# A change to a kernel

A Trainium2 kernel in raw Bass. Each change is traced through the code before it is run; then its result is given, and at the end why.

## The inputs

From the reference program:

~~~python
kernel_name = 'mk_macaron_d2_jaxref_r8_fcd4b0'
~~~

The reference program's inputs, by name, type and shape:

~~~text
L0_attn_x: float32 [16, 256, 128]
L0_attn_Wq: float32 [256, 128]
L0_attn_bq: float32 [256]
L0_attn_Wk: float32 [256, 128]
L0_attn_bk: float32 [256]
L0_attn_Wv: float32 [128, 128]
L0_attn_bv: float32 [128]
L0_attn_Wo: float32 [128, 128]
L0_attn_bo: float32 [128]
L0_attn_head_norm_w: float32 [16, 8]
L0_attn_lq1: float32 [16, 8]
L0_attn_lk1: float32 [16, 8]
L0_attn_lq2: float32 [16, 8]
L0_attn_lk2: float32 [16, 8]
L0_ffn_router_w: float32 [8, 128]
L0_ffn_experts_bias: float32 [8]
L0_ffn_w1: float32 [8, 128, 256]
L0_ffn_w3: float32 [8, 128, 256]
L0_ffn_w2: float32 [8, 256, 128]
L0_ffn_sw1: float32 [1, 128, 256]
L0_ffn_sw3: float32 [1, 128, 256]
L0_ffn_sw2: float32 [1, 256, 128]
L1_attn_q_w: float32 [128, 128]
L1_attn_k_w: float32 [128, 128]
L1_attn_v_w: float32 [128, 128]
L1_attn_o_w: float32 [128, 128]
L1_attn_cs_w1: float32 [32, 128]
L1_attn_cs_b1: float32 [32]
L1_attn_cs_w2: float32 [16, 32]
L1_attn_cs_b2: float32 [16]
L1_attn_decay_params: float32 [16, 8]
L1_ffn_ln_gamma: float32 [128]
L1_ffn_ln_beta: float32 [128]
L1_ffn_fc1_q: int32 [128, 512]
L1_ffn_fc1_scales: float32 [1, 512]
L1_ffn_fc1_bias: float32 [512]
L1_ffn_fc2_q: int32 [512, 128]
L1_ffn_fc2_scales: float32 [4, 128]
L1_ffn_fc2_bias: float32 [128]
~~~

## The kernel

This version passes the check below. Parts that the changes do not touch are left out, as marked.

~~~python
from contextlib import ExitStack
import numpy as np
import concourse.bass as bass
from concourse import mybir
F32 = mybir.dt.float32
F32R = mybir.dt.float32r
F16 = mybir.dt.float16
BF16 = mybir.dt.bfloat16
I32 = mybir.dt.int32
ALU = mybir.AluOpType
ACT = mybir.ActivationFunctionType
AX = mybir.AxisListType
P = 128
TG = 4
GN = TG * P
LN_EPS = 1e-5
REGION = 4096 + 256
PAD = 16
SLOT = 256
SLOTS = 39
# ... lines 21 to 27 stand in the diff
class Counted:
    def __init__(self, engine, sem):
        self.engine, self.sem, self.n = engine, sem, 0
# ... lines 31 to 35 left out
class Names:
# ... lines 37 to 43 left out
    def sem(self, name):
        sem = self.nc.alloc_semaphore(f"{self.prefix}_{name}")
        self.sems.append(sem)
        return sem
    def sb(self, name, shape, dt):
        return self.ctx.enter_context(self.nc.sbuf_tensor(f"{self.prefix}_{name}", shape, dt))
    def ps(self, name, shape, dt):
        return self.ctx.enter_context(self.nc.psum_tensor(f"{self.prefix}_{name}", shape, dt))
# ... lines 52 to 58 left out
        self.engine, self.sem, self.per_round = engine, sem, per_round
    def begin(self, g):
        self.g, self.k = g, 0
    def __call__(self, instruction, apart=None):
# ... lines 63 to 74 left out
        D, E = w["router_T"].shape
        NE, H = E + 1, w["w1"].shape[2]
        NC = H // P
        nm = Names(nc, ctx, "exp")
# ... lines 79 to 86 left out
        self.earlier = nm.sb("earlier", [P, P], F16)
# ... lines 88 to 101 left out
        self.before = nm.sb("before", [P, P], F32)
# ... lines 103 to 112 left out
        w, E = self.w, self.region.shape[1]
# ... lines 114 to 121 left out
def sorted_moe(nc, tag, x, ident, neghalf, made, ew, first_layer, fetched_here, x_in=None, later=None, deq=None, ahead=0, fetch=None, begin=None):
    w = ew.w
    E = ew.router_hi.shape[1]
    NE = E + 1
    H = ew.up_hi.shape[3]
    NC = H // P
    NT = x.shape[1] - TG
    NG = NT // TG
    TB = 2 * TG
    BATCHES = [(ahead, NG)] if ahead else [(0, 1), (1, 2)] + [(g, g + 2) for g in range(2, NG, 2)]
    assert ahead in (0, NG - 1)
    NB = len(BATCHES)
    J = SLOT // P
    XR, HR, YR = 8, 4, 4
# ... lines 136 to 144 stand in the diff
    items = halves[:lead]
    for s in range(SLOTS):
        items.append(("slot", s))
        if (s + 1) % apart == 0 and (s + 1) // apart <= between:
            items += halves[lead + (s + 1) // apart - 1:][:1]
    items += halves[lead + between:]
    NI = len(items)
    at = {item: i for i, item in enumerate(items)}
    def shared_upto(i):
        return sum(kind == "shared" for kind, _ in items[:i + 1])
    def next_slot(i):
        kind, n = items[i]
        if kind == "slot":
            return n + 1 if n + 1 < SLOTS else None
        return 0 if i + 1 == at["slot", 0] else None
# ... lines 160 to 171 left out
    with ExitStack() as ctx:
        nm = Names(nc, ctx, tag)
        if first_layer:
# ... lines 175 to 211 left out
        before = nm.sb("before", [P, E], F32)
# ... lines 213 to 223 left out
        expert_tab = nm.sb("expert_tab", [P, SLOTS], I32)
        own_region = nm.sb("own_region", [P, SLOTS], F32)
        place = nm.sb("place", [P, 2, J], F32)
        dest = nm.sb("dest", [P, SLOTS, J], I32)
        xg = nm.sb("xg", [P, XR, J, ROW], F16)
        xgT = nm.sb("xgT", [P, 2, 2, SLOT], F16)
# ... lines 230 to 233 left out
        y_sb = nm.sb("y_sb", [P, YR, J, P], F32)
        if fetched_here:
            yg = fetch.yg if fetch else nm.sb("yg", [P, YG, TG, 2, P], F32)
        if deq:
            w1 = nm.sb("w1", list(deq.hi1.shape), F32)
            w1g = nm.sb("w1g", list(deq.hi1.shape), F32)
        t_ps = nm.ps("t_ps", [P, 2, 2 * GN], F16)
        g_ps = nm.ps("g_ps", [P, 2, 512], F32)
        u_ps = nm.ps("u_ps", [P, 2, 512], F32)
        o_ps = nm.ps("o_ps", [P, 2, 512], F32)
        small = t_ps[:, 0].bitcast(F32) if ahead else o_ps[:, 1]
        r_ps = small[:, 0:NT * E].rearrange("p (t e) -> p t e", e=E)
        c_ps = small[:, NT * E:NT * E + 2 * (TB + 1) * E].rearrange("p (b t e) -> p b t e", b=2, e=E)
        b_ps = small[:, 512 - 8:512]
        up_in = [nm.sem(f"up_in{e}") for e in range(NE)]
        down_in = nm.sem("down_in")
        up_hi_done = nm.sem("up_hi_done")
        up_split = nm.sem("up_split")
        last_up_split = nm.sem("last_up_split")
        down_hi_done = nm.sem("down_hi_done")
# ... lines 254 to 268 left out
        rows_ready = nm.sem("rows_ready")
        scattered = nm.sem("scattered")
        scattered_first = nm.sem("scattered_first")
        gap_ready = nm.sem("gap_ready")
        tgap_ready = nm.sem("tgap_ready")
        tables_ready = nm.sem("tables_ready")
# ... lines 275 to 298 left out
        s_hi = nm.sem("s_hi")
        s_lo = nm.sem("s_lo")
        s_done = nm.sem("s_done")
        s_added = nm.sem("s_added")
        w1_ready = nm.sem("w1_ready")
        deq_own = nm.sem("deq_own")
        bias1_in_psum = nm.sem("bias1_in_psum")
        bias1_ready = nm.sem("bias1_ready")
        block = ctx.enter_context(nc.Block())
        @block.sync
        def _(sp):
            if begin:
                begin.load(sp)
            if first_layer:
                for e in [E] + list(range(E)):
                    w1, w3 = (w["sw1"][0], w["sw3"][0]) if e == E else (w["w1"][e], w["w3"][e])
                    sp.dma_start(up[:, e, 0, :], w1).then_inc(up_in[e], 16)
                    sp.dma_start(up[:, e, 1, :], w3).then_inc(up_in[e], 16)
                sp.dma_start(down[:, 0:E], w["w2"].rearrange("e (c p) d -> p e c d", p=P)).then_inc(down_in, 16)
                sp.dma_start(down[:, E], w["sw2"][0].rearrange("(c p) d -> p c d", p=P)).then_inc(down_in, 16)
            if later:
                later.load(sp)
            if first_layer:
                sp.wait_ge(zeroed, 2)
                spare = ew.xs[E * REGION:E * REGION + P * PAD]
                sp.dma_start(spare.rearrange("(p r) d -> p (r d)", p=P), ew.zeros[:]).then_inc(spare_in, 16)
            def fetch_rows(s):
                row = sp.value_load(row_tab[0:1, s:s + 1], min_val=0, max_val=E * REGION + P * PAD - SLOT)
# ... lines 327 to 330 left out
                sp.dma_start(xg[:, s % XR], ew.xs[bass.ds(row, SLOT)].rearrange("(j p) d -> p j d", p=P)).then_inc(row_in[s % XR], 16)
            def store_rows(s):
                sp.wait_ge(y_ready, s + 1)
                sp.dma_start(ew.y_slots[s * SLOT:(s + 1) * SLOT].rearrange("(j p) d -> p j d", p=P), y_sb[:, s % YR]).then_inc(y_stored[s % YR], 16)
            if first_layer:
                sp.wait_ge(scattered_first, 2 * FULL_GROUPS * TG * 16)
                sp.wait_ge(tables_ready, 1)
                n_stored = 0
                for s in range(SLOTS):
                    if s == FULL:
                        for n in range(n_stored, FULL - 5):
                            store_rows(n)
                        n_stored = FULL - 5
                        sp.wait_ge(scattered, (2 * (NG - FULL_GROUPS) * TG + 2) * 16)
                        sp.wait_ge(spare_in, 16)
                        sp.wait_ge(tables_ready, 2)
# ... lines 347 to 349 left out
                        n_stored += 1
                for n in range(n_stored, SLOTS):
                    store_rows(n)
# ... lines 353 to 361 stand in the diff
            if fetched_here:
                for t in range(TG):
                    sp.dma_start(yg[:, 0, t], ew.results[:, t]).then_inc(tile_in[t], 16)
# ... lines 365 to 372 left out
        def _(pool):
# ... lines 374 to 377 left out
            def scatter(g):
                if g >= ahead:
                    batch = next(b for b in range(NB) if BATCHES[b][0] <= g < BATCHES[b][1])
                    pool.wait_ge(rows_ready, batch + 1)
                    pool.wait_ge(xn_lo, g - ahead + 1)
                for t in range(g * TG, (g + 1) * TG):
                    for k in range(2):
# ... lines 385 to 391 stand in the diff
                    nc.gpsimd.tensor_tensor(ew.up_lo[:, e], up[:, e], ew.up_hi[:, e], ALU.subtract).then_inc(last_up_split, 1)
            def pads():
                pool.wait_ge(pads_ready, 1)
                for k, unit in enumerate((PAD, 1)):
                    nc.gpsimd.indirect_dma_start(
                        out=ew.xs.rearrange("(n r) d -> n (r d)", r=unit),
                        out_offset=bass.IndirectOffsetOnAxis(ap=pad_rows[:, k:k + 1], axis=0),
                        in_=ew.zeros[:, 0:unit * ROW], in_offset=None).then_inc(scattered, 16)
            def send(s):
                pool.wait_ge(dest_ready, s + 1)
                pool.wait_ge(y_ready, s + 1)
                for j in range(J):
# ... lines 404 to 406 left out
            if first_layer:
# ... lines 408 to 427 left out
        def _(a):
# ... lines 429 to 472 left out
            def keep_y(s):
                i = at["slot", s]
                a.wait_ge(y_in_psum, i + 1)
                if s >= YR:
                    a.wait_ge(y_stored[s % YR], 16 * (1 if first_layer else J) * (s // YR))
                nc.scalar.activation(y_sb[:, s % YR].rearrange("p j d -> p (j d)"), o_ps[:, i % 2, 0:J * P], ACT.Copy).then_inc(y_ready, 1)
# ... lines 479 to 522 left out
        def _(dve):
# ... lines 524 to 541 left out
            def low(g):
                dve.wait_ge(xn_hi, g - ahead + 1)
                rows_of = xh_of(g)
                nc.vector.tensor_tensor(rows_of[:, :, P:2 * P], xn[:, g % 2], rows_of[:, :, 0:P], ALU.subtract).then_inc(xn_lo, 1)
# ... lines 546 to 553 left out
            def route(b):
# ... lines 555 to 561 left out
                nc.vector.tensor_tensor(gap[:, tiles], top[:, 0, 0:n], top[:, 1, 0:n], ALU.subtract).then_inc(gap_ready, 1)
# ... lines 563 to 565 left out
            def place_rows(b):
# ... lines 567 to 571 left out
                with nc.allow_low_precision(reason="whole numbers below 2**24"):
                    nc.vector.tensor_reduce(rows[:, :, tiles], placed[:, :, 0:n], op=ALU.add, axis=AX.X).then_inc(rows_ready, 1)
# ... lines 574 to 589 left out
            def fill_tables(slots, part):
# ... lines 591 to 594 left out
                if part == 1:
                    with nc.allow_low_precision(reason="whole numbers below 2**24"):
                        nc.vector.tensor_reduce(expert_tab[:, slots], passed[:, 0:n], op=ALU.add, axis=AX.X)
# ... lines 598 to 601 left out
            def make_full_tables():
                nslots = NT * P // SLOT
                step(nc.vector.tensor_tensor(n_of[:], run[:], ew.region[:], ALU.subtract))
                step(nc.vector.tensor_tensor(filled[:], n_of[:].unsqueeze(2).broadcast_to([P, E, nslots]),
                                             ew.slot_row[:, 1:nslots + 1].unsqueeze(1).broadcast_to([P, E, nslots]), ALU.is_ge))
                step(nc.vector.tensor_reduce(slots_of[:], filled[:], op=ALU.add, axis=AX.X))
                step(nc.vector.tensor_scalar(slots_of[:], slots_of[:], float(SLOT), None, ALU.mult))
                nc.vector.tensor_scalar(jump[:], slots_of[:], -1.0, float(REGION), ALU.mult, ALU.add)
                step(nc.vector.tensor_tensor_scan(upto[:], all_one[:], slots_of[:], 0.0, ALU.mult, ALU.add))
                step(nc.vector.tensor_tensor(before[:], upto[:], slots_of[:], ALU.subtract))
                nc.vector.tensor_scalar(taken[:, 0:E], upto[:], float(FULL * SLOT), None, ALU.min)
# ... lines 613 to 620 stand in the diff
                rest_of = slice(FULL, SLOTS)
                if part == 0:
                    step(nc.vector.tensor_tensor(n_of[:], run[:], ew.region[:], ALU.subtract))
                    if FULL:
                        step(nc.vector.tensor_tensor(n_of[:], n_of[:], taken[:, 0:E], ALU.subtract))
                    step(nc.vector.tensor_tensor(filled[:], n_of[:].unsqueeze(2).broadcast_to([P, E, nslots]),
                                                 ew.slot_row[:, 0:nslots].unsqueeze(1).broadcast_to([P, E, nslots]), ALU.is_gt))
                if part == 1:
                    step(nc.vector.tensor_reduce(slots_of[:], filled[:], op=ALU.add, axis=AX.X))
                    step(nc.vector.tensor_scalar(slots_of[:], slots_of[:], float(SLOT), None, ALU.mult))
                    step(nc.vector.tensor_scalar(jump[:], slots_of[:], -1.0, float(REGION), ALU.mult, ALU.add))
                if part == 2:
                    if FULL:
                        step(nc.vector.tensor_tensor(jump[:], jump[:], taken[:, 1:E + 1], ALU.add))
                        step(nc.vector.tensor_tensor(jump[:], jump[:], taken[:, 0:E], ALU.subtract))
                    step(nc.vector.tensor_tensor_scan(upto[:], all_one[:], slots_of[:], 0.0, ALU.mult, ALU.add))
                if part in (3, 4, 5):
                    fill_tables(rest_of, part - 3)
# ... lines 639 to 646 stand in the diff
                    step(nc.vector.tensor_tensor(shift_a[:], before[:], ew.region[:], ALU.subtract))
                    nc.vector.tensor_copy(bounds[:, 0], ew.region[:])
                    step(nc.vector.tensor_tensor(bounds[:, 1], ew.region[:], taken[:, 0:E], ALU.add))
                if part == 1:
                    step(nc.vector.tensor_tensor(shift_b[:], upto[:], slots_of[:], ALU.subtract))
                    step(nc.vector.tensor_tensor(shift_b[:], shift_b[:], bounds[:, 1], ALU.subtract))
                    step(nc.vector.tensor_scalar(shift_b[:], shift_b[:], float(FULL * SLOT), None, ALU.add))
                if part == 2:
                    nc.vector.tensor_tensor(jumps[:, 1], shift_b[:], shift_a[:], ALU.subtract)
                    nc.vector.tensor_copy(jumps[:, 0, 0:1], shift_a[:, 0:1])
                    step(nc.vector.tensor_tensor(jumps[:, 0, 1:], shift_a[:, 1:], shift_b[:, 0:E - 1], ALU.subtract))
            def find_places(part):
                flat = rows[:].rearrange("p k t -> p (k t)")
                if part == 0:
                    step(nc.vector.tensor_tensor(beyond[:], flat.unsqueeze(2).broadcast_to([P, 2 * NT, 2 * E]),
                                                 bounds[:].rearrange("p k e -> p (k e)").unsqueeze(1).broadcast_to([P, 2 * NT, 2 * E]), ALU.is_ge))
                if part == 1:
                    step(nc.vector.tensor_tensor(beyond[:], beyond[:], jumps[:].rearrange("p k e -> p (k e)").unsqueeze(1).broadcast_to(
                        [P, 2 * NT, 2 * E]), ALU.mult))
# ... lines 666 to 672 left out
            def split_low(e, n):
                dve.wait_ge(up_hi_done, n + 1)
                nc.vector.tensor_tensor(ew.up_lo[:, e], up[:, e], ew.up_hi[:, e], ALU.subtract).then_inc(up_split, 1)
            def split_down(part):
# ... lines 677 to 681 left out
                nc.vector.tensor_tensor(ew.down_lo[:, part], down[:, part], ew.down_hi[:, part], ALU.subtract).then_inc(down_split, 1)
# ... lines 683 to 690 left out
            def shared_low(g):
                for c in range(NC):
# ... lines 693 to 695 left out
                        dve.wait_ge(s_done, (n - HR) // NC + 1)
                    nc.vector.tensor_tensor(h_lo[:, n % HR], h[:, c], h_hi[:, n % HR], ALU.subtract).then_inc(s_lo, 1)
            def shared_add(g):
# ... lines 699 to 730 stand in the diff
                    dve.wait_ge(u_ready, at["slot", s - 2] + 1)
                nc.vector.tensor_copy(xgT[:, s % 2].rearrange("p a n -> p (a n)"), t_ps[:, s % 2, 0:2 * SLOT]).then_inc(gT_ready, 1)
            def address(s):
                words = xg[:, s % XR, :, 2 * P:].bitcast(F32)
                step(nc.vector.scalar_tensor_tensor(place[:, s % 2], words[:, :, 0], own_region[:, s:s + 1], words[:, :, 1],
                                                    ALU.not_equal, ALU.add))
                nc.vector.tensor_tensor(dest[:, s], place[:, s % 2], ew.own_row[:, s], ALU.min).then_inc(dest_ready, 1)
            def item_low(i):
# ... lines 739 to 741 left out
                nc.vector.tensor_tensor(h_lo[:, i % HR], h[:, i % 2], h_hi[:, i % HR], ALU.subtract).then_inc(lo_ready, 1)
            def item_h(i):
                dve.wait_ge(act_ready, i + 1)
                dve.wait_ge(u_ready, i + 1)
                nc.vector.tensor_tensor(h[:, i % 2], act[:, i % 2], u_ps[:, i % 2], ALU.mult).then_inc(h_ready, 1)
            def item_add(i):
                k = items[i][1]
                dve.wait_ge(y_in_psum, i + 1)
                xs = x[:, k * J:(k + 1) * J].rearrange("p t d -> p (t d)")
                nc.vector.scalar_tensor_tensor(xs, o_ps[:, i % 2, 0:J * P], 0.5, xs, ALU.mult, ALU.add).then_inc(s_added, 1)
            def item(i):
                s = next_slot(i)
                if s is not None:
                    keep_gT(s)
                    if not first_layer:
                        address(s)
                if i >= 1:
                    item_low(i - 1)
                if i >= 3 and items[i - 3][0] == "shared":
                    item_add(i - 3)
                item_h(i)
# ... lines 763 to 769 left out
            nc.vector.memset(either[:], 0.0)
            if first_layer:
                nc.vector.memset(ew.ones[:], 1.0)
# ... lines 773 to 779 stand in the diff
                place_rows(0)
                item(1)
# ... lines 782 to 791 stand in the diff
                shift_of(0)
                if first_layer:
                    dve.wait_ge(ew.consts_in, ew.CONSTS)
# ... lines 795 to 797 left out
            if first_layer:
# ... lines 799 to 805 left out
                nc.vector.tensor_tensor(ew.router_lo[:], ew.router[:], ew.router_hi[:], ALU.subtract).then_inc(router_split, 1)
# ... lines 807 to 812 left out
            order = [E] + list(range(E - POOL_SPLITS)) if first_layer else []
            for g in range(0 if ahead else NG + 3):
# ... lines 815 to 820 left out
                    route(b)
                    place_rows(b)
                if 0 <= g - 2 < NG:
# ... lines 824 to 829 stand in the diff
                    shared_add(g - 3)
                if g + 3 < NG:
                    shift_of(g + 3)
                if order and (g == 0 or g >= 3):
                    split_low(order.pop(0), max(g - 2, 0))
                if first_layer and g == 1:
                    split_down(slice(E, NE))
                if first_layer and g == NG + 1:
# ... lines 838 to 846 stand in the diff
                    make_tables(i - 4)
                if first_layer and 10 <= i <= 12:
                    prepare_places(i - 10)
                if first_layer and i in PLACES_AT:
                    find_places(PLACES_AT.index(i))
                item(i)
            item_low(NI - 1)
            for i in range(NI, NI + 3):
                if items[i - 3][0] == "shared":
# ... lines 856 to 858 left out
            dve.wait_ge(s_added, shared_upto(NI) if ahead else NG)
# ... lines 860 to 884 left out
        def _(pe):
# ... lines 886 to 894 left out
            def router_product(g):
                pe.wait_ge(xT_ready, g - ahead + 1)
                if g > ahead:
                    pe.wait_ge(rows_ready, sum(end <= g for _, end in BATCHES))
                for t in range(TG):
                    cols = slice(t * P, (t + 1) * P)
                    out = r_ps[:, g * TG + t]
                    parts = [(0, ew.router_hi), (0, ew.router_lo), (1, ew.router_hi)]
# ... lines 903 to 905 left out
            def ranks(b):
# ... lines 907 to 909 left out
                if b >= 2:
                    pe.wait_ge(rows_ready, b - 1)
# ... lines 912 to 917 left out
            def shared_up(g):
                for c in range(NC):
                    n = g * NC + c
                    for which, ps, done in ((0, g_ps, s_g), (1, u_ps, s_u)):
                        if n >= 2:
                            pe.wait_ge(s_act if which == 0 else s_h, n - 1)
                        cols = slice(c * P, (c + 1) * P)
# ... lines 925 to 927 left out
            def shared_down(g):
# ... lines 929 to 931 left out
                for t in range(TG):
                    n = 0
                    cols = slice(t * P, (t + 1) * P)
# ... lines 935 to 951 left out
            def expert_of(s):
                if FULL and s == FULL:
                    pe.wait_ge(tables_ready, 2)
# ... lines 955 to 970 left out
            def half_up(k):
                i = at["shared", k]
                g, rows_of = k * J // TG, slice(k * SLOT % GN, k * SLOT % GN + SLOT)
                for which, ps, done in ((0, g_ps, g_ready), (1, u_ps, u_ready)):
                    if i >= 2:
                        pe.wait_ge(act_ready if which == 0 else h_ready, i - 1)
                    for c in range(NC):
                        for n, (wt, part) in enumerate(((ew.up_hi, 0), (ew.up_hi, 1), (ew.up_lo, 0))):
                            last = nc.tensor.matmul(ps[:, i % 2, c * SLOT:(c + 1) * SLOT], wt[:, E, which, c * P:(c + 1) * P],
# ... lines 980 to 986 left out
                    else:
                        pe.wait_ge(s_added, shared_upto(i - 2))
            def half_down(k):
                i = at["shared", k]
                pe.wait_ge(lo_ready, i + 1)
                bank_read(i)
                for j in range(J):
                    n = 0
                    for c in range(NC):
                        cols = slice(c * SLOT + j * P, c * SLOT + (j + 1) * P)
                        for hp, wp in ((h_hi, ew.down_hi), (h_hi, ew.down_lo), (h_lo, ew.down_hi)):
                            last = nc.tensor.matmul(o_ps[:, i % 2, j * P:(j + 1) * P], hp[:, i % HR, cols], wp[:, E, c],
# ... lines 999 to 1001 left out
            def expert_down(s):
                e = experts.pop(s)
                i = at["slot", s]
                pe.wait_ge(lo_ready, i + 1)
                bank_read(i)
                for j in range(J):
                    n = 0
                    for c in range(NC):
                        cols = slice(c * SLOT + j * P, c * SLOT + (j + 1) * P)
                        for hp, wp in ((h_hi, ew.down_hi), (h_hi, ew.down_lo), (h_lo, ew.down_hi)):
                            rhs = wp[:, bass.ds(e, 1), c].rearrange("p a d -> p (a d)")
                            last = nc.tensor.matmul(o_ps[:, i % 2, j * P:(j + 1) * P], hp[:, i % HR, cols], rhs,
# ... lines 1014 to 1016 left out
            pe.wait_ge(router_split, 1) if first_layer else None
            if not ahead:
                transpose_x(0)
            for g in range(0 if ahead else NG + 3):
# ... lines 1021 to 1031 left out
                if 1 <= g <= NG:
                    if first_layer and g == 1:
                        pe.wait_ge(up_split, 1)
                    shared_up(g - 1)
            if first_layer:
# ... lines 1037 to 1045 left out
            def item_down(i):
                kind, n = items[i]
                if kind == "slot":
                    expert_down(n)
                else:
                    half_down(n)
            def bias_product():
                pe.wait_ge(w1_ready, 1)
                for c in range(deq.NC):
                    last = nc.tensor.matmul(b_ps[:, c:c + 1], w1[:, c * P:(c + 1) * P], later.cols[:, 1:2], start=True, stop=True)
                last.then_inc(bias1_in_psum, 1)
            if not ahead:
                pe.wait_ge(s_added, NG)
                pe.wait_ge(tables_ready, 1)
                expert_of(0)
                transpose_rows(0)
            for i in range(NI):
                if ahead and i == 1:
# ... lines 1064 to 1076 stand in the diff
                if ahead and i == 2:
                    ranks(0)
                if i >= 2:
                    item_down(i - 2)
            item_down(NI - 2)
            item_down(NI - 1)
# ... lines 1083 to 1085 left out
        nm = Names(nc, ctx, "fetched")
# ... lines 1087 to 1090 left out
class DiffWeights:
    def __init__(self, nc, ctx, w):
        self.w = w
        nm = Names(nc, ctx, "later")
# ... lines 1095 to 1118 left out
class LastWeights:
    def __init__(self, nc, ctx, w):
# ... lines 1121 to 1123 left out
        nm = Names(nc, ctx, "last")
        self.q1 = nm.sb("q1", [P, F], I32)
        self.q2 = nm.sb("q2", [P, F // P, P], I32)
        self.s1 = nm.sb("s1", [P, F], F32)
        self.s2 = nm.sb("s2", [P, F // P, P], F32)
        self.cols = nm.sb("cols", [P, 2 + F // P], F32)
        self.bias2 = nm.sb("bias2", [P, P], F32)
# ... lines 1131 to 1136 left out
        self.ffn_in = nm.sem("ffn_in")
        self.lin_in = nm.sem("lin_in")
    def load(self, sp):
        w = self.w
        sp.dma_start(self.q1[:], w["fc1_q"]).then_inc(self.ffn_in, 16)
        sp.dma_start(self.s1[:], w["fc1_scales"].broadcast_to(self.s1.shape)).then_inc(self.ffn_in, 16)
        sp.dma_start(self.q2[:], w["fc2_q"].rearrange("(c p) d -> p c d", p=P)).then_inc(self.ffn_in, 16)
        sp.dma_start(self.s2[:], w["fc2_scales"].unsqueeze(0).broadcast_to(self.s2.shape)).then_inc(self.ffn_in, 16)
        sp.dma_start(self.cols[:], w["ffn1_cols"]).then_inc(self.ffn_in, 16)
        sp.dma_start(self.bias2[:], w["fc2_bias"].broadcast_to([P, P])).then_inc(self.ffn_in, 16)
# ... lines 1147 to 1153 left out
    FFN_LOADS, LIN_LOADS = 6 * 16, 7 * 16
# ... lines 1155 to 1157 left out
        nm = Names(nc, ctx, "deq")
        self.NC = F // P
        self.hi1 = nm.sb("fc1_hi", [P, F], F16)
        self.lo1 = nm.sb("fc1_lo", [P, F], F16)
        self.w2 = nm.sb("w2", [P, self.NC, P], F32)
        self.bias1 = nm.sb("bias1", [P, self.NC], F32)
        self.bias2 = later.bias2
        self.bias2_parts = nm.sb("bias2_parts", [P, P], BF16)
        self.share = nm.sb("share", [P, P], BF16)
        self.left = nm.sb("left", [P, 2, P], F32)
class NextNorm:
    def __init__(self, nc, ctx, tiles, done):
        nm = Names(nc, ctx, "next")
# ... lines 1171 to 1181 left out
def quantized_ffn(nc, tag, x, ident, neghalf, made, w, out_tiles=None, stored=None, ew=None, fetch=None, following=None):
    NC = w.NC
    NG = x.shape[1] // TG - 1
    with ExitStack() as ctx:
        nm = Names(nc, ctx, tag)
# ... lines 1187 to 1269 left out
        def _(a):
# ... lines 1271 to 1275 left out
            def silu(g, c):
# ... lines 1277 to 1279 left out
                nc.scalar.activation(y[:, g % 2, c], y_ps[:, c], ACT.Silu, bias=w.bias1[:, c:c + 1]).then_inc(y_ready, 1)
# ... lines 1281 to 1297 left out
        def _(dve):
# ... lines 1299 to 1339 left out
            def low(g):
                dve.wait_ge(hT_hi_ready, g + 1)
                nc.vector.tensor_tensor(hT_lo[:, g % 2], t_ps[:], hT_hi[:, g % 2], ALU.subtract).then_inc(hT_ready, 1)
# ... lines 1343 to 1407 left out
        def _(pe):
# ... lines 1409 to 1415 left out
            def up(g, c):
# ... lines 1417 to 1420 left out
                parts = [(w.hi1, hT_hi), (w.hi1, hT_lo), (w.lo1, hT_hi)]
# ... lines 1422 to 1424 left out
            def down(g):
# ... lines 1426 to 1431 left out
                for t in range(TG):
                    cols = slice(t * P, (t + 1) * P)
# ... lines 1434 to 1446 left out
def diff_attention(nc, tag, x, ident, neghalf, made, later, ew, routed):
# ... lines 1448 to 1450 left out
    S = 2 * P
# ... lines 1452 to 1461 left out
    KB = 64
# ... lines 1463 to 1478 left out
    with ExitStack() as ctx:
        nm = Names(nc, ctx, tag)
# ... lines 1481 to 1628 left out
        rows_ready = nm.sem("rows_ready")
        scattered = [nm.sem(f"scattered{i}") for i in range(2)]
# ... lines 1631 to 1664 left out
        def _(sp):
# ... lines 1666 to 1716 left out
            if routed:
                for i in range(2):
                    sp.wait_ge(scattered[i], len(range(i, routed - 1, 2)) * 2 * TG * 16)
        @block.gpsimd
        def _(pool):
# ... lines 1722 to 1769 left out
            def scatter(g, i):
                if i == 0:
                    pool.wait_ge(rows_ready, g + 1)
                    pool.wait_ge(n_lo, g + 1)
                t, k = divmod(i, 2)
                nc.gpsimd.indirect_dma_start(
                    out=ew.xs, out_offset=bass.IndirectOffsetOnAxis(ap=ew.rows[:, k, g * TG + t:g * TG + t + 1], axis=0),
                    in_=ew.xh[:, g % 2, t], in_offset=None).then_inc(scattered[g % 2], 16)
            def turn(A, B, C, D, par):
                norms, routes, places, sends = groups(D)
                for u in range(STEPS):
# ... lines 1781 to 1783 left out
                    if A is not None:
                        if u in (12, 13):
                            j = u - 12
                            pool.wait_ge(pack_hi, A * 4 + 1 + j)
                            nc.gpsimd.tensor_tensor(q_pack[:, j, :, HD:2 * HD], rot[:, j, 0:MAPS],
                                                    q_pack[:, j, :, 0:HD], ALU.subtract).then_inc(pack_lo_q, 1)
                        if u in (16, 17):
                            j = u - 16
                            pool.wait_ge(pack_hi, A * 4 + 3 + j)
                            nc.gpsimd.tensor_tensor(k_pack[:, j, :, 2 * HD:3 * HD], rot[:, j, MAPS:],
                                                    k_pack[:, j, :, 0:HD], ALU.subtract).then_inc(pack_lo_k, 1)
# ... lines 1795 to 1824 left out
        def _(a):
# ... lines 1826 to 1851 left out
            def turn(A, B, C, D, par):
                norms, routes, places, sends = groups(D)
                for u in range(STEPS):
# ... lines 1855 to 1869 left out
                    if norms is not None:
                        if u in NORMALISE_AT:
                            normalise(norms, NORMALISE_AT[u])
                        if u == 18:
                            a.wait_ge(n_xn_ready, len(NORMALISE_AT) * (norms + 1))
                            if norms >= 2:
                                a.wait_ge(scattered[norms % 2], norms // 2 * 2 * TG * 16)
# ... lines 1877 to 1936 left out
        def _(dve):
# ... lines 1938 to 1951 left out
            dve.wait_ge(later.diff_in, later.DIFF_LOADS)
            share = o[:, 0].rearrange("p h d -> p (h d)")
            nc.vector.memset(share, 1.0 / P).then_inc(share_ready, 1)
            def fold_bias():
# ... lines 1956 to 1963 left out
                nc.vector.tensor_tensor(wqkv_lo[:], folded, wqkv_hi[:], ALU.subtract).then_inc(prepared, 1)
# ... lines 1965 to 1970 left out
            def prepare_packs():
                nc.vector.tensor_copy(ident_h[:], ident[:]).then_inc(prepared, 1)
                dve.wait_ge(v_zeroed, 1)
                for rows, at in ((slice(0, KB), HD), (slice(KB, P), 3 * HD)):
                    nc.vector.memset(v[rows, :, :, :, at:at + 1].rearrange("p a b c d -> p (a b c) d"), 1.0).then_inc(packs_ready, 1)
# ... lines 1976 to 2036 left out
            def norm_part(g, u):
# ... lines 2038 to 2052 left out
                if u == 19:
                    dve.wait_ge(n_hi, g + 1)
                    nc.vector.tensor_copy(n_words[:, g % 2, :, 1], ew.pair_row[:, g * TG:(g + 1) * TG])
                    nc.vector.tensor_tensor(ew.xh[:, g % 2, :, P:2 * P], n_xn[:], ew.xh[:, g % 2, :, 0:P], ALU.subtract).then_inc(n_lo, 1)
# ... lines 2057 to 2094 left out
            def number_rows(g):
                own.settle()
                with nc.allow_low_precision(reason="whole numbers below 2**24"):
                    nc.vector.tensor_reduce(ew.rows[:, :, g * TG:(g + 1) * TG], placed[:], op=ALU.add, axis=AX.X).then_inc(rows_ready, 1)
# ... lines 2099 to 2145 left out
            def turn(A, B, C, D, par):
                norms, routes, places, sends = groups(D)
                for u in range(STEPS):
# ... lines 2149 to 2172 left out
                    if A is not None:
# ... lines 2174 to 2181 left out
                        if u == 3:
                            dve.wait_ge(xT_hi_ready, A + 1)
                            nc.vector.scalar_tensor_tensor(xT_lo[:], m_ps[:, 0, 0:S], 1.0, xT_hi[:],
                                                           ALU.add, ALU.subtract).then_inc(xT_ready, 1)
# ... lines 2186 to 2216 left out
        def _(pe):
# ... lines 2218 to 2238 left out
            def scores_T(C, e):
# ... lines 2240 to 2250 left out
                cols = out[:, 0:len(equal) * wd].rearrange("p (n q) -> p n q", q=wd)[:, :, 0:KB]
# ... lines 2252 to 2285 left out
            def router_product(g):
                pe.wait_ge(n_xT_ready, g + 1)
                for t in range(TG):
                    cols = slice(t * P, (t + 1) * P)
# ... lines 2290 to 2310 left out
            def turn(A, B, C, D, par):
                norms, routes, places, sends = groups(D)
                for u in range(STEPS):
# ... lines 2314 to 2351 left out
                    if u == 5 and D is not None:
# ... lines 2353 to 2366 left out
                        for j in range(2):
                            for c in range(4):
                                at = (c % 2) * S + j * P
# ... lines 2370 to 2454 left out
            pe.wait_ge(later.diff_in, later.DIFF_LOADS)
# ... lines 2456 to 2459 left out
def linear_attention(nc, tag, x, ident, neghalf, made, later, norm):
# ... lines 2461 to 2463 left out
    S = 2 * P
# ... lines 2465 to 2469 left out
    with ExitStack() as ctx:
        nm = Names(nc, ctx, tag)
# ... lines 2472 to 2495 left out
        o_ps = nm.ps("o_ps", [P, 2, GN], F32)
# ... lines 2497 to 2556 left out
        def _(a):
            a.wait_ge(later.lin_in, later.LIN_LOADS)
# ... lines 2559 to 2616 left out
        def _(dve):
# ... lines 2618 to 2639 left out
            def low(g, b):
                dve.wait_ge(xT_hi_ready, g + 1)
                nc.vector.tensor_tensor(xT_lo[:, b], tkq_ps[:], xT_hi[:, b], ALU.subtract).then_inc(xT_ready, 1)
# ... lines 2643 to 2649 left out
            dve.wait_ge(later.lin_in, later.LIN_LOADS)
# ... lines 2651 to 2680 left out
            def add_out(g, b):
                dve.wait_ge(y_used, (g + 1) * NF)
                xs = x[:, bass.ds(g * TG, TG)].rearrange("p t d -> p (t d)")
                nc.vector.tensor_tensor(xs, xs, o_ps[:, b], ALU.add).then_inc(x_added, 1)
# ... lines 2685 to 2784 left out
def build(nc, phases, x_d, const, ins, out_d):
    T = x_d.shape[0] * x_d.shape[1] // P
    NG = T // TG
    with ExitStack() as ctx:
        nm = Names(nc, ctx, "all")
# ... lines 2790 to 2796 left out
        later = DiffWeights(nc, ctx, ins)
# ... lines 2798 to 2819 left out
        last = LastWeights(nc, ctx, ins)
# ... lines 2821 to 2852 left out
    E = d["router_T"].shape[1]
# ... lines 2854 to 2891 left out
def program(nc, arrays, phases="abcdef"):
    ins = {k: nc.dram_tensor(f"in_{k}", v.shape, mybir.dt.from_np(v.dtype), kind="ExternalInput").ap()
# ... lines 2894 to 2904 left out
~~~

## The check

Each version is built for the chip and then run in the instruction-level simulator with its race detector on. The run must end, and the outputs must be finite and agree with the reference within bounds. A version can fail by a data race, a semaphore race, a deadlock, NaN or inf, wrong values, a read of memory that it has not written, or a refusal by the build. The simulator fills memory that was never written with NaN and refuses most reads of bytes that still belong to an earlier tile.

## Change 1, to the kernel above

~~~diff
--- before.py
+++ after.py
@@ -21,7 +21,7 @@
 ROW = 2 * P + 4
 NO_TOKEN = 1 << 20
 LAMBDA_INIT = 0.8 - 0.6
-LEAD = (10, 3, 9)
+LEAD = (7, 4, 8)
 ADDED = 1
 FULL_GROUPS = 6
 FETCH_RING = 4
@@ -136,9 +136,13 @@
     YG = 2 if first_layer else 4
     AHEAD = 4
     LAST = -3.0e38
-    FULL = -(-(2 * FULL_GROUPS * GN - E * (SLOT - 1)) // SLOT) if first_layer else 0
+    full_groups = ahead or FULL_GROUPS if first_layer or ahead else 0
+    FULL = max(0, -(-(2 * full_groups * GN - E * (SLOT - 1)) // SLOT))
     STORE_LAG = XR + 3
     PLACES_AT = (22, 24, 26)
+    TABLES_AT = 8
+    DEQUANTIZE_AT = 14
+    DEQUANTIZE_PARTS = 8
     POOL_SPLITS = 3
     halves = [("shared", k) for k in range(NT * P // SLOT if ahead else 0)]
     lead, between, apart = LEAD
@@ -353,9 +357,13 @@
                 for i in range(YR):
                     sp.wait_ge(y_stored[i], 16 * len(range(i, SLOTS, YR)))
             else:
-                sp.wait_ge(scattered, (2 * (NT - max(ahead - 1, 0) * TG) + 2) * 16)
-                sp.wait_ge(tables_ready, 1)
+                if FULL:
+                    sp.wait_ge(scattered_first, 2 * TG * 16)
+                    sp.wait_ge(tables_ready, 1)
                 for s in range(SLOTS):
+                    if s == FULL:
+                        sp.wait_ge(scattered, (2 * (NT - ahead * TG) + 2) * 16)
+                        sp.wait_ge(tables_ready, 2 if FULL else 1)
                     fetch_rows(s)
                 for i in range(YR):
                     sp.wait_ge(y_stored[i], 16 * J * len(range(i, SLOTS, YR)))
@@ -385,7 +393,7 @@
                         nc.gpsimd.indirect_dma_start(
                             out=ew.xs, out_offset=bass.IndirectOffsetOnAxis(ap=rows[:, k, t:t + 1], axis=0),
                             in_=xh_of(g)[:, t - g * TG], in_offset=None).then_inc(
-                                scattered_first if first_layer and g < FULL_GROUPS else scattered, 16)
+                                scattered_first if g < full_groups else scattered, 16)
             def split_last():
                 pool.wait_ge(up_hi_done, NE)
                 for e in range(E - POOL_SPLITS, E):
@@ -613,8 +621,11 @@
                 step(nc.vector.tensor_scalar(before[:], before[:], float(FULL * SLOT), None, ALU.min))
                 nc.vector.memset(taken[:, E:], 0.0)
                 step(nc.vector.tensor_tensor(taken[:, 0:E], taken[:, 0:E], before[:], ALU.subtract))
+            def make_full_rows():
                 for part in range(3):
                     fill_tables(slice(0, FULL), part)
+                if not first_layer:
+                    step(nc.vector.tensor_scalar(own_region[:, 0:FULL], expert_tab[:, 0:FULL], float(REGION), None, ALU.mult))
                 nc.vector.tensor_copy(row_tab[:, 0:FULL], slot_at[:, 0:FULL]).then_inc(tables_ready, 1)
             def make_tables(part):
                 nslots = NT * P // SLOT
@@ -639,8 +650,8 @@
                 if part == 5:
                     if FULL:
                         step(nc.vector.tensor_scalar(slot_at[:, rest_of], slot_at[:, rest_of], taken[:, 0:1], None, ALU.add))
-                    else:
-                        step(nc.vector.tensor_scalar(own_region[:], expert_tab[:], float(REGION), None, ALU.mult))
+                    if not first_layer:
+                        step(nc.vector.tensor_scalar(own_region[:, rest_of], expert_tab[:, rest_of], float(REGION), None, ALU.mult))
                     nc.vector.tensor_copy(row_tab[:, rest_of], slot_at[:, rest_of]).then_inc(tables_ready, 1)
             def prepare_places(part):
                 if part == 0:
@@ -699,32 +710,38 @@
                 dve.wait_ge(s_done, g + 1)
                 xs = x[:, g * TG:(g + 1) * TG].rearrange("p t d -> p (t d)")
                 nc.vector.scalar_tensor_tensor(xs, o_ps[:, 0], 0.5, xs, ALU.mult, ALU.add).then_inc(s_added, 1)
-            def split_bias():
+            def dequantize(part):
+                q1, q2, s1, s2, cols = later.q1, later.q2, later.s1, later.s2, later.cols
                 of = [slice(32 * i, 32 * i + 32) for i in range(4)]
-                parts = deq.bias2_parts
-                nc.vector.memset(deq.share[0:96], 1.0 / 32)
-                nc.vector.memset(deq.share[of[3]], 0.0)
-                step(nc.vector.tensor_copy(parts[:], later.bias2[:]))
-                step(nc.vector.tensor_tensor(deq.left[:, 0], later.bias2[:], parts[:], ALU.subtract))
-                step(nc.vector.tensor_copy(parts[of[1]], deq.left[of[1], 0]))
-                step(nc.vector.tensor_copy(parts[of[2]], deq.left[of[2], 0]))
-                step(nc.vector.tensor_tensor(deq.left[of[2], 1], deq.left[of[2], 0], parts[of[2]], ALU.subtract))
-                step(nc.vector.tensor_copy(parts[of[2]], deq.left[of[2], 1]))
-            def dequantize():
-                q1, q2, s1, s2, cols = later.q1, later.q2, later.s1, later.s2, later.cols
-                dve.wait_ge(later.ffn_in, later.FFN_LOADS)
-                nc.vector.scalar_tensor_tensor(w1[:], q1[:], -128.0, s1[:], ALU.add, ALU.mult).then_inc(w1_ready, 1)
-                dve.wait_ge(w1_ready, 1)
-                nc.vector.tensor_scalar(w1g[:], w1[:], cols[:, 0:1], None, ALU.mult).then_inc(deq_own, 1)
-                nc.vector.scalar_tensor_tensor(deq.w2[:], q2[:], -128.0, s2[:], ALU.add, ALU.mult)
-                dve.wait_ge(deq_own, 1)
-                nc.vector.tensor_copy(deq.hi1[:], w1g[:]).then_inc(deq_own, 1)
-                split_bias()
-                nc.vector.tensor_scalar(later.bias2[:], later.bias2[:], 0.25, None, ALU.mult)
-                dve.wait_ge(bias1_in_psum, 1)
-                nc.vector.tensor_tensor(deq.bias1[:], b_ps[:, 0:deq.NC], cols[:, 2:2 + deq.NC], ALU.add).then_inc(bias1_ready, 1)
-                dve.wait_ge(deq_own, 2)
-                nc.vector.tensor_tensor(deq.lo1[:], w1g[:], deq.hi1[:], ALU.subtract)
+                bias_parts = deq.bias2_parts
+                if part == 0:
+                    dve.wait_ge(later.ffn_in, later.FFN_LOADS)
+                    nc.vector.scalar_tensor_tensor(w1[:], q1[:], -128.0, s1[:], ALU.add, ALU.mult).then_inc(w1_ready, 1)
+                if part == 1:
+                    dve.wait_ge(w1_ready, 1)
+                    nc.vector.tensor_scalar(w1g[:], w1[:], cols[:, 0:1], None, ALU.mult).then_inc(deq_own, 1)
+                if part == 2:
+                    nc.vector.scalar_tensor_tensor(deq.w2[:], q2[:], -128.0, s2[:], ALU.add, ALU.mult)
+                if part == 3:
+                    dve.wait_ge(deq_own, 1)
+                    nc.vector.tensor_copy(deq.hi1[:], w1g[:]).then_inc(deq_own, 1)
+                if part == 4:
+                    nc.vector.memset(deq.share[0:96], 1.0 / 32)
+                    nc.vector.memset(deq.share[of[3]], 0.0)
+                    step(nc.vector.tensor_copy(bias_parts[:], later.bias2[:]))
+                    step(nc.vector.tensor_tensor(deq.left[:, 0], later.bias2[:], bias_parts[:], ALU.subtract))
+                if part == 5:
+                    step(nc.vector.tensor_copy(bias_parts[of[1]], deq.left[of[1], 0]))
+                    step(nc.vector.tensor_copy(bias_parts[of[2]], deq.left[of[2], 0]))
+                    step(nc.vector.tensor_tensor(deq.left[of[2], 1], deq.left[of[2], 0], bias_parts[of[2]], ALU.subtract))
+                if part == 6:
+                    step(nc.vector.tensor_copy(bias_parts[of[2]], deq.left[of[2], 1]))
+                    nc.vector.tensor_scalar(later.bias2[:], later.bias2[:], 0.25, None, ALU.mult)
+                    dve.wait_ge(bias1_in_psum, 1)
+                    nc.vector.tensor_tensor(deq.bias1[:], b_ps[:, 0:deq.NC], cols[:, 2:2 + deq.NC], ALU.add).then_inc(bias1_ready, 1)
+                if part == 7:
+                    dve.wait_ge(deq_own, 2)
+                    nc.vector.tensor_tensor(deq.lo1[:], w1g[:], deq.hi1[:], ALU.subtract)
             def keep_gT(s):
                 dve.wait_ge(gT_in_psum, s + 1)
                 if s >= 2:
@@ -773,7 +790,9 @@
             if ahead:
                 words = xh_of(ahead)[:, :, 2 * P:].bitcast(F32)
                 nc.vector.tensor_copy(words[:, :, 1], ew.pair_row[:, ahead * TG:])
+                make_full_tables()
                 shift_of(ahead)
+                make_full_rows()
                 low(ahead)
                 item(0)
                 route(0)
@@ -782,10 +801,6 @@
                 item(2)
                 for part in range(3):
                     make_pads(part)
-                item(3)
-                item(4)
-                for part in range(6):
-                    make_tables(part)
             else:
                 statistics(0)
                 statistics(1)
@@ -824,6 +839,7 @@
                     shared_low(g - 2)
                 if FULL and g == FULL_GROUPS - 1:
                     make_full_tables()
+                    make_full_rows()
                 for n in ahead_at(g):
                     statistics(n)
                 if g >= 3:
@@ -838,9 +854,11 @@
                     split_down(slice(0, E))
             if not ahead:
                 keep_gT(0)
-            for i in range(5 if ahead else 0, NI):
-                if deq and i == LEAD[0] - 2:
-                    dequantize()
+            for i in range(3 if ahead else 0, NI):
+                if ahead and 0 <= i - TABLES_AT < 6:
+                    make_tables(i - TABLES_AT)
+                if deq and 0 <= i - DEQUANTIZE_AT < DEQUANTIZE_PARTS:
+                    dequantize(i - DEQUANTIZE_AT)
                 if first_layer and 1 <= i <= 3:
                     make_pads(i - 1)
                 if first_layer and 4 <= i <= 9:
@@ -1064,13 +1082,13 @@
                     transpose_x(ahead)
                 if ahead and i == 2:
                     router_product(ahead)
-                if deq and i == LEAD[0] - 2:
+                if deq and i == DEQUANTIZE_AT + 4:
                     bias_product()
                 s = next_slot(i)
                 if s is not None:
                     if s == 0:
                         pe.wait_ge(tables_ready, 1)
-                        pe.wait_ge(bias1_ready, 1)
+                        pe.wait_ge(rows_ready, 1)
                         expert_of(0)
                     transpose_rows(s)
                 item_up(i)
~~~

### Trace

1. The hunks, in order.
- `LEAD` becomes (7, 4, 8), which moves the slots in `items`.
- `full_groups`/`FULL` now become nonzero for an `ahead` layer, and the schedule constants `TABLES_AT` 8, `DEQUANTIZE_AT` 14 and `DEQUANTIZE_PARTS` 8 appear.
- SP waits on `scattered_first` and `tables_ready` 1, then at `s == FULL` on `scattered` and `tables_ready` 2.
- Pool's scatter picks its semaphore by `g < full_groups`.
- `make_full_rows` is split from `make_full_tables` and also writes `own_region[:, 0:FULL]`. Part 5 writes only `rest_of`.
- `dequantize` is cut into 8 parts (`w1`, `w1g`, `deq.*`, `b_ps`, `bias1_ready`).
- The DVE prologue is reordered. Tables run at items 8..13 and dequantize parts at 14..21.
- PE runs `bias_product` at item 18, and `pe.wait_ge(bias1_ready, 1)` becomes `pe.wait_ge(rows_ready, 1)`.

2. Sizes. SLOTS = 39 fits E = 8 with 8192 routed rows (32 + 7), so NG = 8, NT = 32 and ahead = 7. First layer: 2\*6\*512 - 8\*255 = 4104, giving FULL 17, the same as before. Ahead layer: 7168 - 2040 = 5128, giving FULL 21. Halves: 4096/256 = 16. `items`: shared 0..6 at 0..6; slots 0..7 at 7..14; shared 7 at 15; slot 8 at 16, 9 at 17, 10 at 18, 11 at 19, 12 at 20, 13 at 21. All 16 halves are placed: 7, then 4 between, then 5.

3. Do the scatter counts agree? The old wait was 2\*(32 - 6\*4) + 2 = 18 increments, so groups 6 and 7 plus two pads are issued here. Now group 6 goes to `scattered_first`: 8\*16 = 128, equal to `2 * TG * 16`. Group 7 and the pads give 10\*16, equal to `(2 * (NT - ahead * TG) + 2) * 16`. The counts agree. Earlier groups are waited for by the previous phase's SP on its `scattered[i]`.

4. Are the first 21 slots full before group 7 is routed? `make_full_tables()` reads `run` before `route(0)`/`place_rows(0)`, so it sees 7 groups. `filled` uses `slot_row[:, 1:nslots + 1]` with `is_ge`, so it counts whole slots only, and at least 21 are guaranteed. The allocation of `taken` is in left-out lines, so whether it exists for this layer cannot be settled here.

5. Table readiness. `make_full_rows` increments `tables_ready` to 1 in the prologue; part 5 at i = 13 makes it 2. The slot-0 wait at PE item 6 needs 1. `expert_of(21)` waits for 2 by `if FULL and s == FULL`. SP's wait at s = 21 needs 2. `address(0)` at item 6 reads `own_region[:, 0]`, written under `if not first_layer` through `step`. For s >= 21 it is written at i = 13, before slot 21 is addressed. No gap is visible.

6. Could the waits form a cycle? DVE part 6 at i = 20 waits `bias1_in_psum`, raised by PE at item 18. PE needs at most DVE's work through item 17 to get there, and `w1_ready` comes from DVE i = 14. DVE at i = 20 has already finished item 19. There is no cycle. Pool's `scatter(7)` needs rows and `xn_lo`, both produced in the prologue; pads come before `item(3)`.

7. The PSUM placement of the bias product. `small = t_ps[:, 0].bitcast(F32) if ahead`, and `b_ps = small[:, 512 - 8:512]`. `t_ps` is [P, 2, 1024] fp16, 2 KiB per half, so `b_ps` is words 504..511 of the bank behind `t_ps[:, 0]`. The slot-0 branch formerly waited on `bias1_ready` unconditionally, so every ahead layer is a deq layer and this address applies. `keep_gT(s)` reads `t_ps[:, s % 2, 0:2 * SLOT]`: for even s, words 0..255 of that same bank. The values do not overlap; the bank does.

8. Formerly `bias_product` ran at item 8, slot 0's transpose at item 9, and `pe.wait_ge(bias1_ready, 1)` stood between them. Both the product and DVE's read of it were closed off from slot traffic. Now the product runs among slots, and that wait is gone.

9. Does something else order the product with `keep_gT(10)`? PE at item 17: `next_slot(17)` = 10, so `transpose_rows(10)` fills bank 0. Then `item_up(17)` for slot 9 needs at most `gT_ready` 10, and `item_down(15)` waits `lo_ready` 16, raised by `item_low(15)` inside DVE `item(16)`. PE then begins item 18 with `bias_product()`, whose only printed wait is `pe.wait_ge(w1_ready, 1)`, met since i = 14. DVE `item(17)` starts with `keep_gT(10)`, which waits `gT_in_psum` 11 and copies from bank 0. Its `gT_ready` 11 is wanted only by later PE work, first by `item_up(18)`, after the product. Nothing printed makes the product wait for that copy. PE writes words 504.. while DVE may be reading words 0..255 of the same bank and quadrants.

10. The opposite direction. DVE i = 20 part 6 reads `b_ps[:, 0:deq.NC]` after `bias1_in_psum`. PE at item 21 has `next_slot(21)` = 14 and transposes into bank 0. Before that it passed `item_up(20)` (at most `gT_ready` 13 and `h_ready` 19) and `item_down(18)` (`lo_ready` 19), all raised in DVE `item(19)` or earlier. `transpose_rows(14)` naturally needs `gT_ready` 13, from `keep_gT(12)` in `item(19)`. Its body is left out, but no bias wait was added there. `bias1_ready` is no longer awaited by the changed PE line. This read is also unordered with a TensorE write to its bank.

11. Is disjointness of columns enough? The Trainium skill's PSUM page states that TensorE writing and VectorE reading one bank × 32-partition quadrant raise `PSUM_COLLISION` even at disjoint columns, and that guarding must be by bank and quadrant. Both accesses span all quadrants, so step 9 is a genuine conflict.

12. Does the replacement wait protect the routing results? `r_ps` and `c_ps` sit in the same bank; `rows_ready` 1 comes from `place_rows(0)`, after the router and rank reads. Transposing slot 0 after it is sound. The bias columns get no such cover.

13. Dequantize values. Part 4 makes the low parts before part 6 scales `later.bias2` by 0.25, as before. Part 7 waits `deq_own` 2, raised in part 3. The scratch is `w1`, `w1g` and `deq.left` and is not shared with slot work. The values stay intact.

14. Weighing. Counts, tables and dequantize data hold up. The removed `bias1_ready` wait, together with moving the product to item 18, leaves PE and DVE on `t_ps` bank 0 without an edge: first the product against `keep_gT(10)`, then the bias read against `transpose_rows(14)`. The forecast is a data race of the PSUM bank kind. The doubt is whether timing or left-out waits hide it.

Verdict before the run: it fails with a data race (chance of passing: 17 in 100).

### Result

The version failed with a data race.

~~~text
PsumBankConflict: PSUM bank conflict (core 0): PE WRITE(moe1_t_ps) and the earlier DVE READ(moe1_t_ps) both use PSUM bank 0, partitions 0-31, and nothing orders them: the earlier instruction is DVE instruction #1575 and engine PE is only synchronized with DVE instructions through #1572.
Prior Instruction I-20337 : DVE TensorCopy wait:S[moe1_u_ready]>=17 out=[dt.float16@moe1_xgT_set:[[1024, 128], [1, 512]]] in=[dt.float16@moe1_t_ps_set:[[2048, 128], [1, 512]]]  update:S[moe1_gT_ready]++1
Current Instruction I-21924 :  PE Matmult wait:S[moe1_w1_ready]>=1 out=[dt.float32@moe1_t_ps_set+504:[[1024, 128], [1, 1]]] in=[dt.float32@last_cols_set+1:[[6, 128], [1, 1]], dt.float32@moe1_w1_set:[[512, 128], [1, 128]]] start_tensor_calc=True stop_tensor_calc=True tile_size=(128, 128) tile_position=(0, 0) 
~~~

## Trying a fix

Step 9 found it: DVE #1575 is `keep_gT(10)`, whose `u_ready` 17 is slot 8's item 16 plus 1. The matmul waits only for `w1_ready`; PE has synchronized with DVE through #1572. Step 10's read needs `bias1_ready` before `transpose_rows(14)`.

~~~diff
--- before.py
+++ after.py
@@ -1084,5 +1084,8 @@
                     router_product(ahead)
                 if deq and i == DEQUANTIZE_AT + 4:
+                    pe.wait_ge(gT_ready, next_slot(i))
                     bias_product()
+                if deq and i == DEQUANTIZE_AT + 7:
+                    pe.wait_ge(bias1_ready, 1)
                 s = next_slot(i)
                 if s is not None:
~~~

At item 18 `next_slot(i)` is 11, so the product follows `keep_gT(10)`. At item 21 PE waits for DVE's bias read from i = 20, before slot 14 enters bank 0. DVE reaches both increments with PE work already issued, so no cycle appears. Slot 12's transpose precedes the bias read through `gT_in_psum` 13 and leaves its columns alone. The remaining doubt is a fault elsewhere that the first conflict hid. Chance of passing: 85 in 100.

The patched version passed the check.

The run confirms that with both waits no conflict is reported; the patched version was not run on a chip. It cures the fault. PE gives up starting the product and slot 11's transpose before the copy, and item 21 before part 6's bias read. The second wait was not tested alone. Calling `bias_product()` after `item_up(18)` could replace the first wait, if its left-out lines wait as step 9 says.

## Why change 1 failed

The deciding rule is bank × quadrant. It comes from the Trainium skill's PSUM page, which gives an error and wrong reads for such overlaps even at disjoint columns, so on a chip the run could end with that error and read wrong values whenever the two coincide (not run). Before the change, the product ran at item 8, and slot 0's transpose at item 9 waited for `bias1_ready`.

The trace in hindsight. The forecast was right, and by the real cause. Step 9 decided it.

Step 13 is false in "Part 4 makes the low parts": part 4 forms only `deq.left[:, 0]`, and `deq.left[:, 1]` comes in part 5. Its conclusion stands, since the split reads `later.bias2` only in part 4, before part 6 scales it, and the later steps of the split in parts 5 and 6 read `deq.left` and `bias_parts`.

Step 2's E and NG were inferred, and steps 9 and 10 leaned on left-out waits. The message settles 9. Step 10's second race, the bias read against `transpose_rows(14)`, was not reported; the patched version orders that pair with a wait of its own, so no run shows whether a left-out wait already did. The doubt in step 4 about `taken` is settled for the simulator, since the patched version keeps that code and passes.

To carry over. When a small matmul that borrows spare columns of a PSUM bank is moved in a schedule, or the wait after it is replaced, list every other engine's access to that bank, at any column, in the 32-partition quadrants that the matmul writes, around the new place, and find the semaphore that orders each one; disjoint columns do not help.
